# A change to a kernel

A Trainium2 kernel in Tile. Each change is traced through the code before it is run; then its result is given, and at the end why.

## The inputs

The reference program's inputs, by name, type and shape:

~~~text
L0_attn_x: float32 [8, 256, 128]
L0_attn_in_w: float32 [256, 128]
L0_attn_in_b: float32 [256]
L0_attn_conv_w: float32 [256, 1, 4]
L0_attn_conv_b: float32 [256]
L0_attn_xp_w: float32 [32, 256]
L0_attn_xp_b: float32 [32]
L0_attn_out_w: float32 [128, 16]
L0_attn_out_b: float32 [128]
L0_ffn_w1_w: float32 [512, 128]
L0_ffn_w1_s: float32 [512]
L0_ffn_w2_w: float32 [512, 128]
L0_ffn_w2_s: float32 [512]
L0_ffn_h1_w: float32 [512, 512]
L0_ffn_h1_s: float32 [512]
L0_ffn_h2_w: float32 [512, 512]
L0_ffn_h2_s: float32 [512]
L0_ffn_w3_w: float32 [128, 512]
L0_ffn_w3_s: float32 [128]
L1_attn_wq: float32 [128, 1024]
L1_attn_wk: float32 [128, 1024]
L1_attn_wv: float32 [128, 1024]
L1_attn_wo: float32 [1024, 128]
L1_attn_W1: float32 [16, 64, 64]
L1_attn_b1: float32 [16, 1, 64]
L1_attn_theta: float32 [16, 64, 1]
L1_attn_theta_bias: float32 [16, 1, 1]
L1_attn_alpha: float32 [64]
L1_attn_gamma: float32 [16, 1, 64]
L1_attn_beta: float32 [16, 1, 64]
L1_ffn_gate_w: float32 [8, 128]
L1_ffn_gate_b: float32 [8]
L1_ffn_w1: float32 [8, 128, 512]
L1_ffn_b1: float32 [8, 512]
L1_ffn_w2: float32 [8, 512, 128]
L1_ffn_b2: float32 [8, 128]
L1_ffn_sw1: float32 [128, 512]
L1_ffn_sb1: float32 [512]
L1_ffn_sw2: float32 [512, 128]
L1_ffn_sb2: float32 [128]
~~~

## The kernel

This version passes the check below. Parts that the changes do not touch are left out, as marked.

~~~python
from contextlib import ExitStack
import numpy as np
import concourse.bacc as bacc
import concourse.bass as bass
import concourse.tile as tile
from concourse import mybir
from concourse._compat import with_exitstack
from concourse.bass_utils import run_bass_kernel_spmd
from concourse.masks import make_identity
F32 = mybir.dt.float32
AF = mybir.ActivationFunctionType
ALU = mybir.AluOpType
AX = mybir.AxisListType
P = 128
B, S, D = 8, 256, 128
NS = 16
DI = 256
FF = 512
NX = 3 * NS
H, HD, K = 16, 64, 64
HH = H // 2
NCH = S // K
NBP = B // 2
HC = H * HD
E = 8
NE = E + 1
TB = NBP * P
NT = NCH * NBP
NJ = 2 * B * S // P + E - 1
GJ = 3
NG = NJ // GJ
CAP = B * S + P
NXG = E * CAP + (NJ - 2 * B * S // P) * P
ROW = D + 2
SLOTS = (5, 2, 1, 4, 0, 3)
EARLY, ROUTE = 6, 5
AT_SILU, AT_SILU_1, AT_XP = 7, 10, 11
FFN = ((0, 2), (1, 11), (2, 16), (3, 3), (4, 4))
SHARED = ((4, 3), (5, 4), (14, 4), (15, 2), (16, 3))
ROUTED = ((6, 5), (7, 4), (8, 6), (9, 5), (10, 4), (11, 6), (12, 5), (13, 3), (14, 2))
RESULTS = ((15, 2), (16, 4), (17, 2))
C_EW2, C_EB1, C_EB2 = FF, 2 * FF, 2 * FF + 4
NEW = C_EB2 + D
I32 = mybir.dt.int32
C_INB, C_CW, C_CB = 0, 2, 10
C_W1S, C_W2S, C_H1S, C_H2S = 12, 16, 20, 24
C_ALPHA, C_INVK, C_XPB = 28, 29, 30
NCOL = C_XPB + 1
R_B1, R_BE = 0, HC
R_G, R_TH = 0, HC
@with_exitstack
def tile_two_layers(ctx: ExitStack, tc: tile.TileContext, t: dict, out: bass.AP):
    nc = tc.nc
    const = ctx.enter_context(tc.tile_pool(name="const", bufs=1))
    small = ctx.enter_context(tc.tile_pool(name="small", bufs=2))
    ps1 = ctx.enter_context(tc.tile_pool(name="ps1", bufs=4, space=bass.MemoryType.PSUM))
    ps2 = ctx.enter_context(tc.tile_pool(name="ps2", bufs=2, space=bass.MemoryType.PSUM))
    side = {}
    side_ctx = ExitStack()
    side["ffn"] = side_ctx.enter_context(tc.tile_pool(name="ffn", bufs=1, side="right"))
    def bank(name):
        return ps1.tile([P, 512], F32, tag="bank", name=name)
    def two_banks(name):
        return ps2.tile([P, 2, 512], F32, tag="two", name=name)
    def resident(name, shape):
        return const.tile(shape, F32, tag=name, name=name)
    def resident_i(name, shape):
        return const.tile(shape, I32, tag=name, name=name)
    def load(name, shape, pool=const):
        sb = pool.tile(shape, F32, tag=name, name=name)
        nc.sync.dma_start(out=sb, in_=t[name])
        return sb
# ... lines 73 to 104 left out
    x1 = [resident(f"x1_{n}", [P, NBP, D]) for n in range(NCH)]
# ... lines 106 to 110 left out
    def transfer(**what):
        ins = nc.gpsimd.indirect_dma_start(**what).ins
        tc.add_manual_dep(
            ins, turn[0].name,
            mybir.DependencyInfo(mybir.DependencyClass.NoSync, mybir.DependencyReason.DATA),
            reason="in turn",
        )
        return ins
    def rsqrt(dst, src, scale, eps, width):
        v = small.tile([P, H], F32, tag="rs_v", name="rs_v")
        nc.gpsimd.tensor_scalar(v[:, :width], src, scale, eps, ALU.mult, ALU.add)
        turn[:] = [nc.gpsimd.tensor_tensor(dst, v[:, :width], neg_half[:, :width], ALU.pow).ins]
    pending = []
    def later(f):
        pending.append(f)
    def flush():
        now, pending[:] = pending[:], []
        for f in now:
            f()
    def flush_all():
        while pending:
            flush()
    def ln_stats(src):
        st = small.tile([P, NBP, 6], F32, tag="ln_st", name="ln_st")
        mv = small.tile([P, NBP, 2], F32, tag="ln_mv", name="ln_mv")
        for i in range(NBP):
            nc.vector.bn_stats(st[:, i, :], src[:, i, :])
        for i in range(NBP):
            nc.vector.bn_aggr(mv[:, i, :], st[:, i, :])
        rstd = small.tile([P, NBP], F32, tag="ln_r", name="ln_r")
        rsqrt(rstd, mv[:, :, 1], 1.0, 1e-5, NBP)
        return mv, rstd
    def ln_apply_T(src, stats, xn, dstT):
        mv, rstd = stats
        pt = bank("ln_pt").rearrange("p (i q) -> p i q", i=NBP)
        for i in range(NBP):
            nc.vector.tensor_scalar(
                xn[:, i, :], src[:, i, :], mv[:, i, 0:1], rstd[:, i : i + 1], ALU.subtract, ALU.mult
            )
            nc.tensor.transpose(pt[:, i, :], xn[:, i, :], ident)
        nc.scalar.copy(dstT, pt)
# ... lines 152 to 157 left out
    def empty_rows(pool):
        rows = pool.tile([P, ROW], F32, tag="empty", name="empty", bufs=1)
        nc.gpsimd.memset(rows, 0.0)
        nc.gpsimd.memset(rows[:, D : D + 1], float(2 * B * S))
        nc.gpsimd.memset(rows[:, D + 1 : ROW], -1.0)
        return rows
    slot = resident_i("slot", [P, NT, 2])
    second = resident("second", [P, NT])
    nc.gpsimd.iota(
        second.bitcast(I32), [[P, NT]], base=B * S, channel_multiplier=1
# ... lines 168 to 174 left out
    ready = []
    def scatter(tt, k, rows):
        ins = transfer(
            out=xg_dram,
            out_offset=bass.IndirectOffsetOnAxis(ap=slot[:, tt, k : k + 1], axis=0),
            in_=rows,
            in_offset=None,
        )
        tc.declare_no_dep(ins, group="scatter", reason="distinct rows")
        tc.add_to_no_dep_group("scatter", ins)
    def ffn_steps(n):
        s = {}
        def first(m):
            if m == 0:
                s["g"] = ffn.tile([P, 4, TB], F32, tag="g", name="g", bufs=2)
# ... lines 190 to 194 left out
            gs = ffn.tile([P, TB], F32, tag="gs", name="gs", bufs=2)
# ... lines 196 to 201 left out
        def hidden(w, c, src, dst, m):
            if m == 0:
                s[dst] = ffn.tile([P, 4, TB], F32, tag="g", name=dst, bufs=2)
            pm = bank("pm")
            for k in range(4):
                nc.tensor.matmul(
                    pm, lhsT=w[:, k, m * P : (m + 1) * P], rhs=s[src][:, k, :],
                    start=(k == 0), stop=(k == 3),
                )
            nc.scalar.activation(s[dst][:, m, :], pm, AF.Gelu, scale=cols[:, c + m : c + m + 1])
        def mix(half):
            if half == 0:
                s["po"] = bank("po0")
            for bp in (2 * half, 2 * half + 1):
                for k in range(4):
                    nc.tensor.matmul(
                        s["po"][:, bp * D : (bp + 1) * D], lhsT=s["g2"][:, k, bp * P : (bp + 1) * P],
                        rhs=w3[:, k, :], start=(bp == 0 and k == 0), stop=False,
                    )
        def join():
            nc.tensor.matmul(
                s["po"], lhsT=ysp[:, n].rearrange("p x k -> p (x k)"),
                rhs=out_w.rearrange("p b d -> p (b d)"), start=False, stop=True,
            )
            later(residual)
        def last():
            mix(1)
            join()
        def residual():
            nc.vector.tensor_tensor(
                x1[n], x1[n], s["po"].rearrange("p (b d) -> p b d", b=NBP), ALU.add
            )
            s["stats"] = ln_stats(x1[n])
            later(norm)
        def norm():
            s["row"] = const.tile([P, NBP, ROW], F32, tag="xn1", name="xn1")
            s["xn"] = s["row"][:, :, 0:D]
            ln_apply_T(x1[n], s["stats"], s["xn"], xnT[n])
            nc.gpsimd.tensor_copy(s["row"][:, :, D], second[:, mine])
            nc.gpsimd.tensor_tensor(x1[n], x1[n], kc[:, None, :].to_broadcast([P, NBP, D]), ALU.add)
            later(gates)
        def gates():
            s["pg"] = bank("pg")[:, : NBP * (E + H)].rearrange("p (b c) -> p b c", b=NBP)
            for bp in range(NBP):
                nc.tensor.matmul(s["pg"][:, bp, :], lhsT=xnT[n][:, bp, :], rhs=gw, start=True, stop=True)
            later(scores)
        def scores():
            sg = small.tile([P, NBP, E + H], F32, tag="sg", name="sg")
            nc.vector.tensor_tensor(
                sg, s["pg"], gb[:, None, :].to_broadcast([P, NBP, E + H]), ALU.add
            )
            nc.scalar.activation(sg, sg, AF.Sigmoid)
            later(lambda: rates(sg))
        def rates(sg):
            nc.vector.tensor_scalar(eta[:, n], sg[:, :, E : E + H], te, None, ALU.mult)
            s["s"] = sg[:, :, 0:E]
            work = const.tile([P, 7, NBP * E], F32, tag="rt", name="rt")
            s["w"] = [work[:, i, :] for i in range(7)]
            choose(0)
            later(lambda: choose(1))
        def t_e(ap):
            return ap.rearrange("p (t e) -> p t e", e=E)
        def e_t(ap):
            return ap.rearrange("p (e t) -> p e t", e=E)
        mine = slice(n * NBP, (n + 1) * NBP)
        def choose(k):
# ... lines 268 to 274 left out
            mr = small.tile([P, NBP], F32, tag="tk_mr", name="tk_mr") if k else s["row"][:, :, D + 1]
# ... lines 276 to 286 left out
        def find_slots():
# ... lines 288 to 297 left out
            slot_f = small.tile([P, NBP, 2], F32, tag="slot_f", name="slot_f")
# ... lines 299 to 313 left out
    with (
        tc.tile_pool(name="l0", bufs=1) as l0, tc.tile_pool(name="l0b", bufs=2) as l0b,
        tc.manual_schedule(engines=by_hand),
    ):
        out_b = l0.tile([P, D], F32, tag="out_b", name="out_b")
# ... lines 319 to 323 left out
        xp_w = l0.tile([P, 2, 64], F32, tag="xp_w", name="xp_w")
# ... lines 325 to 327 left out
        w3s = l0.tile([P, D], F32, tag="w3s", name="w3s")
        nc.sync.dma_start(out=w3s, in_=t["w3s"].partition_broadcast(P))
        out_w = ffn.tile([P, NBP, D], F32, tag="out_w", name="out_w")
# ... lines 331 to 333 left out
        wk = load("wk", [P, HC])
        rows_g = l0.tile([P, 2 * HC], F32, tag="rows_g", name="rows_g")
# ... lines 336 to 340 left out
        wo = load("wo", [P, HH, D])
# ... lines 342 to 347 left out
        hp = [l0b.tile([P, B, S + 3], F32, tag="hp", name="hp") for half in range(2)]
        for half in range(2):
            nc.gpsimd.memset(hp[half][:, :, 0:3], 0.0)
        ysp = ffn.tile([P, NCH, 2, K], F32, tag="ysp", name="ysp")
        nc.gpsimd.memset(ysp, 0.0)
        def layernorm0(n, stats):
            xn = l0b.tile([P, NBP, D], F32, tag="ln_xn", name="ln_xn")
            ln_apply_T(x1[n], stats, xn, xnT[n])
            nc.gpsimd.tensor_tensor(
                x1[n], x1[n], out_b[:, None, :].to_broadcast([P, NBP, D]), ALU.add
            )
        hs = []
        def project_in(half):
            for n in range(NCH):
                ph = bank("ph")
                nc.tensor.matmul(
                    ph, lhsT=in_w[:, half * P : (half + 1) * P], rhs=xnT[n], start=True, stop=True
                )
                nc.scalar.activation(
                    hp[half][:, :, 3 + n * K : 3 + (n + 1) * K],
                    ph.rearrange("p (b k) -> p b k", b=B),
                    AF.Identity,
                    bias=cols[:, C_INB + half : C_INB + half + 1],
                )
        def convolve(half):
            hc = l0.tile([P, B, S], F32, tag=f"hc_{half}", name=f"hc_{half}")
# ... lines 374 to 404 left out
        def behind_convolution(ins):
            tc.add_manual_dep(
                ins.ins, convolved.name,
                mybir.DependencyInfo(mybir.DependencyClass.Sync, mybir.DependencyReason.DATA),
                reason="memory",
            )
        for step in steps[4:AT_SILU]:
# ... lines 412 to 418 left out
        xpT = l0b.tile([P, B, S + 3], F32, tag="hp", name="xpT")
# ... lines 420 to 435 left out
        ab = l0.tile([P, 3, S], F32, tag="ab", name="ab")
        nc.sync.dma_start(
            out=ab, in_=xp_dram.rearrange("x b (s w) t -> (x b s) w t", w=3)
        )
        behind = NXG - E * CAP
        nc.sync.dma_start(
            out=xg_dram[E * CAP :, :].rearrange("(j p) d -> p j d", p=P),
            in_=empty[:, None, :].to_broadcast([P, behind // P, ROW]),
        )
        for step in steps[AT_XP:12]:
# ... lines 446 to 449 left out
        th = rows_g[:, R_TH : R_TH + HC]
        nc.vector.tensor_tensor(th, th, wk, ALU.mult)
        nc.vector.tensor_reduce(
            gw[:, E : E + H], th.rearrange("p (h d) -> p h d", h=H), AX.X, ALU.add
# ... lines 454 to 460 left out
        gam2 = resident("gam2", [P, H, HD])
        behind_convolution(nc.gpsimd.tensor_tensor(wv, wv, wk, ALU.subtract))
        nc.gpsimd.tensor_tensor(wv, wv, rows_g[:, R_G : R_G + HC], ALU.mult)
        behind_convolution(nc.gpsimd.tensor_tensor(gam2, gam, gam, ALU.mult))
        behind_convolution(nc.gpsimd.tensor_tensor(beta, beta, gam, ALU.mult))
        bpad = l0.tile([P, HH, P], F32, tag="bpad", name="bpad")
        behind_convolution(nc.gpsimd.tensor_copy(bpad, headT[:, 1, :].unsqueeze(2).to_broadcast([P, HH, P])))
        B0 = rows_b[:, R_B1 : R_B1 + HC].rearrange("p (h d) -> p h d", h=H)
        def centre(src, groups):
            m = small.tile([P, H], F32, tag="cmean", name="cmean")[:, :groups]
            nc.vector.tensor_reduce(m, src, AX.X, ALU.add)
            nc.vector.tensor_scalar(m, m, 1.0 / HD, None, ALU.mult)
            nc.vector.tensor_tensor(
                src, src, m.unsqueeze(2).to_broadcast([P, groups, HD]), ALU.subtract
            )
        centre(W0, HH)
        centre(B0, H)
        nc.scalar.activation(ab[:, 1], ab[:, 1], AF.Silu)
        nc.scalar.activation(ab[:, 0], ab[:, 0], AF.Exp)
        nc.scalar.activation(ab[:, 0], ab[:, 0], AF.Exp, scale=-1.0)
        nc.vector.tensor_tensor(ab[:, 1], ab[:, 1], ab[:, 2], ALU.mult)
        ys = l0.tile([P, S], F32, tag="ys", name="ys")
        nc.vector.tensor_tensor_scan(ys, ab[:, 0], ab[:, 1], 0.0, ALU.mult, ALU.add)
        for par in range(2):
            q = slice(par * 64, par * 64 + 64)
            nc.vector.tensor_copy(ysp[q, :, par, :], ys[q, :].rearrange("p (n k) -> p n k", n=NCH))
        for step in steps[12:14]:
            step()
        ffn1 = ffn_steps(1)
        pf = bank("pf")
        for hp_ in range(HH):
            nc.tensor.matmul(
                pf[:, 0:D], lhsT=wqT[:, hp_, :], rhs=wo[:, hp_, :], start=(hp_ == 0), stop=(hp_ == HH - 1)
            )
        wqo = resident("wqo", [P, D])
        nc.scalar.copy(wqo, pf[:, 0:D])
        pf2 = bank("pf2")[:, 0:D]
        for hp_ in range(HH):
            nc.tensor.matmul(
                pf2, lhsT=bpad[:, hp_, :], rhs=wo[:, hp_, :], start=(hp_ == 0), stop=(hp_ == HH - 1)
            )
        steps[14]()
        nc.vector.scalar_tensor_tensor(kc, shared_w[:, C_EB2:NEW], 0.1, pf2, ALU.mult, ALU.add)
        flush()
        ffn1[0]()
        nc.vector.tensor_tensor(
            wo, wo, headT[:, 0, :].unsqueeze(2).to_broadcast([P, HH, D]), ALU.mult
        )
        ffn1[1]()
        flush()
        for step in ffn1[2:EARLY]:
            step()
            flush()
        flush_all()
    l1 = ctx.enter_context(tc.tile_pool(name="l1", bufs=1, reuse_waits="tile"))
    l1b = ctx.enter_context(tc.tile_pool(name="l1b", bufs=2, reuse_waits="tile"))
    def open_moe():
        side_ctx.close()
        side["moe"] = ctx.enter_context(tc.tile_pool(name="moe", bufs=2, side="right", reuse_waits="tile"))
# ... lines 520 to 523 left out
    def routing_steps():
        r = {}
        def work(name):
            return side["moe"].tile([P, NEW], F32, tag="ew", name=name, bufs=4)
        def constants():
# ... lines 529 to 536 left out
            r["tiles"] = w[:, 100 : 100 + E]
            r["last"] = w[:, 110 : 110 + E]
            r["row"] = w[:, 120 : 120 + NJ]
            r["first"] = w[:, 160 : 160 + NJ]
            r["past"] = w[:, 200 : 200 + NJ * E].rearrange("p (j e) -> p j e", e=E)
            r["full"] = w[:, 520 : 520 + E * NT].rearrange("p (e t) -> p e t", e=E)
        def tiles():
            n_tiles, last, past = r["tiles"], r["last"], r["past"]
            nc.vector.tensor_copy(taken, free)
            for e in range(E):
                reg = nc.sync.value_load(taken[0:1, e : e + 1], min_val=0, max_val=NXG - P)
                ins = nc.sync.dma_start(out=xg_dram[bass.ds(reg, P), :], in_=r["empty"]).ins
                tc.declare_no_dep(ins, group="scatter", reason="distinct rows")
                tc.add_to_no_dep_group("scatter", ins)
            nc.vector.tensor_tensor(last, free, room, ALU.subtract)
            nc.vector.tensor_tensor(
                r["full"], last.unsqueeze(2).to_broadcast([P, E, NT]),
                r["count128"][:, None, :].to_broadcast([P, E, NT]), ALU.is_gt,
            )
            nc.vector.tensor_reduce(n_tiles, r["full"], AX.X, ALU.add)
            nc.vector.tensor_tensor_scan(last, all_ones[:, 0:E], n_tiles, 0.0, ALU.mult, ALU.add)
            nc.vector.tensor_tensor(
                past, last[:, None, :].to_broadcast([P, NJ, E]),
                r["count"][:, :, None].to_broadcast([P, NJ, E]), ALU.is_le,
            )
# ... lines 562 to 565 left out
        def rows():
            past, first, row = r["past"], r["first"], r["row"]
            nc.vector.tensor_tensor(
                past, past, r["tiles"][:, None, :].to_broadcast([P, NJ, E]), ALU.mult
            )
            nc.vector.tensor_reduce(first, past, AX.X, ALU.add)
            nc.vector.tensor_tensor(first, r["count"], first, ALU.subtract)
            nc.vector.tensor_scalar(first, first, float(P), None, ALU.mult)
            nc.vector.scalar_tensor_tensor(first, row, float(CAP // P), first, ALU.mult, ALU.add)
            nc.vector.tensor_copy(xrow, first)
        def results():
            nc.vector.tensor_scalar(
                tile_rank, r["row"], -1.0 / P, float(E), ALU.mult, ALU.add
            )
            load_first_tiles()
        def weights():
            tot = small.tile([P, NT], F32, tag="tk_tot", name="tk_tot")
            nc.vector.tensor_tensor(tot, wgt[:, :, 0], wgt[:, :, 1], ALU.add)
            nc.vector.tensor_scalar(tot, tot, 1e-6, None, ALU.add)
            nc.vector.reciprocal(tot, tot)
            nc.vector.tensor_tensor(wgt, wgt, tot.unsqueeze(2).to_broadcast([P, NT, 2]), ALU.mult)
        return [constants, tiles, rows, results, weights]
    def shared_steps(n, half):
        held = {}
        pairs = slice(2 * half, 2 * half + 2)
        def first():
            held["hid"] = side["moe"].tile([P, 4, 2 * P], F32, tag="hid", name="hid", bufs=1)
            for i in range(2):
# ... lines 594 to 600 left out
                for j in range(2):
                    m = 2 * i + j
                    nc.scalar.activation(
                        held["hid"][:, m, :], pm[:, j, :], AF.Gelu,
                        bias=shared_w[:, C_EB1 + m : C_EB1 + m + 1],
                    )
        def second():
            py = bank("py")[:, : 2 * D]
            for i in range(2):
                for m in range(4):
                    nc.tensor.matmul(
                        py[:, i * D : (i + 1) * D], lhsT=held["hid"][:, m, i * P : (i + 1) * P],
                        rhs=shared_w[:, C_EW2 + m * D : C_EW2 + (m + 1) * D],
                        start=(m == 0), stop=(m == 3),
                    )
            x = x1[n][:, pairs, :]
            later(
                lambda: nc.vector.scalar_tensor_tensor(
                    x, py.rearrange("p (b d) -> p b d", b=2), 0.1, x, ALU.mult, ALU.add
                )
            )
        return [first, second]
    ew, xg, xgT, hidden, ysum, unsummed, ats = {}, {}, {}, {}, {}, [], {}
    def expert_weights(j):
        if j < NJ:
            w = side["moe"].tile([P, NEW], F32, tag="ew", name=f"ew_{j}", bufs=4)
            r = nc.sync.value_load(wrow[0:1, j : j + 1], min_val=0, max_val=E * P)
            nc.sync.dma_start(out=w, in_=t["moe_w"][bass.ds(r, P), :])
            ew[j] = w
    def routed_tokens(g):
        if g < NG:
            xg[g] = side["moe"].tile([P, GJ, ROW], F32, tag="xg", name="xg", bufs=3)
            for i in range(GJ):
                j = g * GJ + i
                r = nc.sync.value_load(xrow[0:1, j : j + 1], min_val=0, max_val=NXG - P)
                nc.sync.dma_start(out=xg[g][:, i, :], in_=xg_dram[bass.ds(r, P), :])
    def routed_tokens_T(g):
        if g < NG:
            pt = bank("pxg")[:, : GJ * P].rearrange("p (j q) -> p j q", j=GJ)
            src = xg.pop(g)
            for j in range(GJ):
                nc.tensor.transpose(pt[:, j, :], src[:, j, 0:D], ident)
            ats[g] = side["moe"].tile([P, GJ], I32, tag="ats", name="ats", bufs=3)
            def places():
                first = small.tile([P, GJ], F32, tag="first", name="first")
                nc.vector.tensor_tensor(
                    first, src[:, :, D + 1], tile_rank[:, g * GJ : (g + 1) * GJ], ALU.is_equal
                )
                nc.vector.scalar_tensor_tensor(
                    ats[g], first, -float(B * S), src[:, :, D], ALU.mult, ALU.add
                )
            later(places)
            xgT[g] = side["moe"].tile([P, GJ, P], F32, tag="xgT", name="xgT")
            nc.scalar.copy(xgT[g], pt)
    def routed_first(j):
        w = ew[j]
        ph = bank("phd")
        hid = side["moe"].tile([P, 4, P], F32, tag="rhid", name="rhid")
# ... lines 659 to 669 left out
    def routed_second(j):
        w = ew[j]
        hid = hidden.pop(j)
        py = bank("pyr")[:, :D]
        for m in range(4):
            nc.tensor.matmul(
                py, lhsT=hid[:, m, :], rhs=w[:, C_EW2 + m * D : C_EW2 + (m + 1) * D],
                start=(m == 0), stop=(m == 3),
            )
        unsummed.append((j, py))
    def routed_sums():
        for j, py in unsummed:
            g, i = divmod(j, GJ)
            if i == 0:
                ysum[g] = side["moe"].tile([P, GJ, D], F32, tag="ys", name="ys", bufs=3)
            nc.vector.tensor_tensor(ysum[g][:, i, :], py, ew.pop(j)[:, C_EB2:NEW], ALU.add)
            ready.append(lambda g=g, i=i: scatter_results(g, i))
        unsummed.clear()
    def scatter_results(g, i):
        ins = transfer(
            out=y_dram, out_offset=bass.IndirectOffsetOnAxis(ap=ats[g][:, i : i + 1], axis=0),
            in_=ysum[g][:, i, :], in_offset=None, bounds_check=2 * B * S - 1, oob_is_err=False,
        )
        tc.declare_no_dep(ins, group="results", reason="distinct rows")
        tc.add_to_no_dep_group("results", ins)
    def load_first_tiles():
        routed_tokens(0)
        for j in range(3):
            expert_weights(j)
        routed_tokens(1)
# ... lines 700 to 707 left out
        if j % GJ == 1:
            routed_tokens_T(j // GJ + 1)
        if j + 1 < NJ:
            routed_first(j + 1)
        if j < NJ:
            routed_second(j)
    def result_steps(n, k):
        held = {}
        def fetch():
            if n < NCH - 1:
                y = side["moe"].tile([P, NEW], F32, tag="ew", name="yc", bufs=4)[:, 0 : NBP * D]
            else:
                y = side["moe"].tile([P, NBP * D], F32, tag="rhid", name="yc")
            held["y"] = y.rearrange("p (b d) -> p b d", b=NBP)
            row = k * B * S + n * TB
            nc.sync.dma_start(
                out=held["y"], in_=y_dram[row : row + TB, :].rearrange("(b p) d -> p b d", p=P)
            )
        def weigh():
            for bp in range(NBP):
                nc.scalar.activation(
                    held["y"][:, bp, :], held["y"][:, bp, :], AF.Copy,
                    scale=wgt[:, n * NBP + bp, k : k + 1],
                )
        def add():
            nc.vector.tensor_tensor(x1[n], x1[n], held["y"], ALU.add)
        return fetch, weigh, add
    Wst = [l1.tile([P, 2, HH, HD], F32, tag=f"W_{bp}", name=f"W_{bp}") for bp in range(NBP)]
    Bst = [l1.tile([P, H, HD], F32, tag=f"B_{bp}", name=f"B_{bp}") for bp in range(NBP)]
    def heads(ap):
        return ap.rearrange("p (h d) -> p h d", h=H)
    ALL = slice(0, H)
    HALVES = (slice(0, HH), slice(HH, H))
    def pairs_of(heads):
        return slice(heads.start // 2, heads.stop // 2)
    def full(ap):
        return ap.rearrange("p a b -> p (a b)")
    def project(xT, w, name):
        pp = two_banks(name)
        for j in range(2):
            nc.tensor.matmul(pp[:, j, :], lhsT=xT, rhs=w[:, j * 512 : (j + 1) * 512], start=True, stop=True)
        return heads(full(pp))
    def transpose_pairs(src, name, bufs=2, heads=ALL, held=None):
        if held is None:
            held = [
                two_banks(f"p{name}").rearrange("p b (h q) -> p b h q", h=HH),
                l1b.tile([P, HH, P], F32, tag=name, name=name, bufs=bufs),
            ]
        pt, dst = held
        part = pairs_of(heads)
        for hp in range(part.start, part.stop):
            for b in range(2):
                rb = slice(b * 64, b * 64 + 64)
                nc.tensor.transpose(
                    pt[:, b, hp, :], src[rb, 2 * hp : 2 * hp + 2, :].rearrange("p a c -> p (a c)"),
                    ident[rb, rb],
                )
        nc.scalar.copy(dst.rearrange("p h (b q) -> p b h q", b=2)[:, :, part], pt[:, :, part])
        return held
    queries = {}
    def query_pairs(c, h0):
        if c not in queries:
            queries[c] = l1b.tile([P, HH, 2 * P], F32, tag="xqT", name="xqT")
        n, half = divmod(c, 2)
        pq = full(two_banks("pq")).rearrange("p (h q) -> p h q", q=2 * P)
        for i in range(HH // 2):
            nc.tensor.matmul(
                pq[:, i, :], lhsT=wq[:, (h0 + i) * P : (h0 + i + 1) * P],
                rhs=xnT[n][:, 2 * half : 2 * half + 2, :], start=True, stop=True,
            )
        nc.scalar.copy(queries[c][:, h0 : h0 + HH // 2, :], pq)
    def apply_W(xT, t0, W, name, stop=True):
        pz = two_banks(name)
        z4 = pz.rearrange("p a (h d) -> p a h d", h=HH)
        opened = []
        for hp in range(HH):
            for b in range(2):
                for a in range(2):
                    ra, rb = slice(a * 64, a * 64 + 64), slice(b * 64, b * 64 + 64)
                    ins = nc.tensor.matmul(
                        z4[rb, a, hp, :], lhsT=xT[ra, hp, t0 + b * 64 : t0 + b * 64 + 64],
                        rhs=W[ra, hp, :] if W is W0 else W[ra, b, hp, :],
                        start=stop or hp == 0, stop=stop,
                    ).ins
                    if hp == HH - 1:
                        opened.append(ins)
        return z4, opened
    def add_bias(dst, z4, bias):
        by_pair = "p (h a) d -> p h a d"
        nc.vector.tensor_tensor(
            dst.rearrange(by_pair, a=2), z4.rearrange("p a h d -> p h a d"),
            bias.rearrange(by_pair, a=2), ALU.add,
        )
    def per_head(ap):
        return ap.unsqueeze(2).to_broadcast([P, ap.shape[1], HD])
    def square(z, heads=ALL, sq=None):
        if sq is None:
            sq = l1b.tile([P, H, HD], F32, tag="scr", name="sq")
        nc.scalar.activation(sq[:, heads], z[:, heads], AF.Square)
        return sq
    def variance(sq, heads=ALL, v=None):
        if v is None:
            v = small.tile([P, H], F32, tag="var", name="var")
        nc.vector.tensor_reduce(v[:, heads], sq[:, heads], AX.X, ALU.add)
        return v
    def inverse_std(sq):
        v = variance(sq)
        r = small.tile([P, H], F32, tag="rstd", name="rstd")
        rsqrt(r, v, 1.0 / HD, 1e-6, H)
        return r
    class Unit:
        def __init__(self, u):
            self.u = u
            self.n, self.bp = divmod(u, NBP)
            self.opened = []
        def old(self):
            return (W0, B0) if self.n == 0 else (Wst[self.bp], Bst[self.bp])
        def keys(self):
            self.xk = l1b.tile([P, H, HD], F32, tag="xk", name="xk", bufs=3)
            nc.scalar.copy(self.xk, project(xnT[self.n][:, self.bp, :], wk, "pk"))
        def keys_T(self):
            _, self.xkT = transpose_pairs(self.xk, "xkT", bufs=1)
        def queries(self, early):
            if early == (self.n == NCH - 1):
                query_pairs(self.u // 2, HH // 2 * (self.u % 2))
        def project_target(self):
            self.pv = project(xnT[self.n][:, self.bp, :], wv, "pv")
        def target(self):
            self.t = l1b.tile([P, H, HD], F32, tag="u", name="u", bufs=1)
            nc.vector.tensor_tensor(self.t, beta, self.pv, ALU.subtract)
        def apply_keys(self):
            self.z4, _ = apply_W(self.xkT, 0, self.old()[0], "pz")
        def states(self):
            self.xh = l1b.tile([P, H, HD], F32, tag="xh", name="xh")
            add_bias(self.xh, self.z4, self.old()[1])
            self.sq = square(self.xh)
        def states_std(self):
            self.r = inverse_std(self.sq)
        def normalise(self, parts=(ALL,)):
            self.er = small.tile([P, H], F32, tag="er", name="er")
            self.g = l1b.tile([P, H, HD], F32, tag="gx", name="gx")
            self.s12 = small.tile([P, 2, H], F32, tag="s12", name="s12")
            for k in parts:
                xh, g = self.xh[:, k], self.g[:, k]
                nc.vector.tensor_tensor(xh, xh, per_head(self.r[:, k]), ALU.mult)
                if k is parts[0]:
                    nc.vector.tensor_tensor(self.er, self.r, eta[:, self.n, self.bp, :], ALU.mult)
                nc.gpsimd.tensor_tensor(g, xh, gam2[:, k], ALU.mult)
                turn[:] = [nc.gpsimd.tensor_tensor(g, g, self.t[:, k], ALU.add).ins]
        def means(self, k=ALL):
            xh, g, s12 = self.xh[:, k], self.g[:, k], self.s12[:, :, k]
            nc.vector.tensor_reduce(s12[:, 0], g, AX.X, ALU.add)
            scr = l1b.tile([P, H, HD], F32, tag="scr", name="scr")[:, k]
            nc.vector.tensor_tensor(scr, g, xh, ALU.mult)
            nc.vector.tensor_reduce(s12[:, 1], scr, AX.X, ALU.add)
            nc.vector.tensor_tensor(s12, s12, per_hd[:, :, k], ALU.mult)
        def gradient(self, k=ALL):
            xh, g = self.xh[:, k], self.g[:, k]
            nc.vector.tensor_tensor(xh, xh, per_head(self.s12[:, 1, k]), ALU.mult)
            nc.vector.tensor_tensor(g, g, xh, ALU.subtract)
            nc.vector.tensor_tensor(g, g, per_head(self.s12[:, 0, k]), ALU.subtract)
            ins = nc.vector.tensor_tensor(g, g, per_head(self.er[:, k]), ALU.mult).ins
            for before in self.opened:
                tc.add_manual_dep(
                    ins, before.name,
                    mybir.DependencyInfo(mybir.DependencyClass.Sync, mybir.DependencyReason.DATA),
                    reason="one bank",
                )
        def cross(self):
            if self.n < NCH - 1:
                return
            pa = two_banks("pa")
            a4 = pa.rearrange("p a (h q) -> p a h q", h=HH)
            q, t0 = queries[self.u // 2], self.u % 2 * P
            for hp in range(HH):
                for b in range(2):
                    for a in range(2):
                        ra, rb = slice(a * 64, a * 64 + 64), slice(b * 64, b * 64 + 64)
                        nc.tensor.matmul(
                            a4[rb, a, hp, :], lhsT=self.xkT[ra, hp, b * 64 : b * 64 + 64],
                            rhs=q[ra, hp, t0 + b * 64 : t0 + b * 64 + 64], start=True, stop=True,
                        )
            if self.u % 2:
                at = side["moe"].tile([P, HC], F32, tag="at", name="at", bufs=1)
            else:
                at = rows_b[:, R_B1 : R_B1 + HC]
            nc.scalar.activation(at, full(pa), AF.Identity, bias=minus_one, scale=-1.0)
            self.at = at.rearrange("p (a h q) -> p a h q", a=2, h=HH)
        def open_queries(self):
            if self.n == NCH - 1:
                self.z4, self.opened = apply_W(
                    queries[self.u // 2], self.u % 2 * P, Wst[self.bp], "pzq", stop=False
                )
        def steps_of_W(self, k=ALL):
            if self.n == NCH - 1:
                part = pairs_of(k)
                for hp in range(part.start, part.stop):
                    for a in range(2):
                        for b in range(2):
                            rb = slice(b * 64, b * 64 + 64)
                            nc.tensor.matmul(
                                self.z4[rb, a, hp, :], lhsT=self.at[rb, a, hp, :],
                                rhs=self.g[rb, 2 * hp + a, :], start=False, stop=(hp == HH - 1),
                            )
                return
            g = self.g
            self.pw = two_banks("pw")
            w4 = self.pw.rearrange("p b (h d) -> p b h d", h=HH)
            for hp in range(HH):
                for a in range(2):
                    for b in range(2):
                        ra, rb = slice(a * 64, a * 64 + 64), slice(b * 64, b * 64 + 64)
                        nc.tensor.matmul(
                            w4[ra, b, hp, :], lhsT=self.xk[rb, 2 * hp + a, :], rhs=g[rb, 2 * hp + a, :],
                            start=True, stop=True,
                        )
            self.w4 = w4
            self.pb = two_banks("pb")
            for j in range(2):
                nc.tensor.matmul(
                    self.pb[:, j, :], lhsT=block_ones, rhs=full(g[:, j * HH : (j + 1) * HH, :]),
                    start=True, stop=True,
                )
        def update(self):
            if self.n == NCH - 1:
                return
            W, b = self.old()
            if self.n == 0:
                W = W0[:, None].to_broadcast([P, 2, HH, HD])
            nc.vector.tensor_tensor(Wst[self.bp], W, self.w4, ALU.subtract)
            nc.vector.tensor_tensor(Bst[self.bp], b, heads(full(self.pb)), ALU.subtract)
        def apply_queries(self):
            if self.n < NCH - 1:
                self.z4, _ = apply_W(queries[self.u // 2], self.u % 2 * P, Wst[self.bp], "pzq")
        def outputs(self, parts=(ALL,)):
            if parts is HALVES:
                self.o = l1b.tile([P, H, HD], F32, tag="xk", name="o", bufs=3)
            else:
                self.o = l1b.tile([P, H, HD], F32, tag="o", name="o", bufs=1)
            self.sq = None
            for k in parts:
                add_bias(self.o[:, k], self.z4[:, :, pairs_of(k)], Bst[self.bp][:, k])
                self.sq = square(self.o, k, self.sq)
        def outputs_std(self):
            self.r = inverse_std(self.sq)
        def last_tables(self):
            root = small.tile([P, 1], F32, tag="root", name="root", bufs=1)
            nc.scalar.activation(root, self.g[:, H - 1, 0:1], AF.Sqrt, bias=root_eps, scale=0.0)
        def last_std(self):
            v = None
            for k in HALVES:
                v = variance(self.sq, k, v)
            self.r = small.tile([P, H], F32, tag="rstd", name="rstd")
            nc.scalar.activation(self.r, v, AF.Sqrt, scale=1.0 / HD, bias=root_eps)
            nc.vector.reciprocal(self.r, self.r)
        def normalise_outputs(self, k=ALL):
            nc.vector.tensor_tensor(self.o[:, k], self.o[:, k], per_head(self.r[:, k]), ALU.mult)
        def outputs_T(self, k=ALL):
            self.oT = transpose_pairs(self.o, "oT", bufs=1, heads=k, held=getattr(self, "oT", None))
        def open_mix(self):
            self.po = bank("po1")[:, :D]
            nc.tensor.matmul(
                self.po, lhsT=xnT[self.n][:, self.bp, :], rhs=wqo, start=True, stop=False
            )
        def mix_heads(self, k=ALL):
            part = pairs_of(k)
            for hp in range(part.start, part.stop):
                nc.tensor.matmul(
                    self.po, lhsT=self.oT[1][:, hp, :], rhs=wo[:, hp, :], start=False,
                    stop=(hp == HH - 1),
                )
        def residual(self):
            x = x1[self.n][:, self.bp, :]
            nc.vector.tensor_tensor(x, x, self.po, ALU.add)
    units = NCH * NBP
    fill = {u: [] for u in range(units + 2)}
    gets = dict(RESULTS)
    steps = ffn1[EARLY:] + ffn_steps(2) + ffn_steps(3)
    for turn_u, k in FFN:
        fill[turn_u] += [steps.pop(0) for _ in range(k)]
    fill[ROUTE - 1] += [open_moe]
    route = routing_steps()
    shared = [step for n in range(NCH) for half in range(2) for step in shared_steps(n, half)]
    for turn_u, k in SHARED:
        fill[turn_u] += [shared.pop(0) for _ in range(k)]
    fill[ROUTE] += route
    routed = [lambda j=j: routed_step(j) for j in range(NJ + 1)]
    for turn_u, k in ROUTED:
        fill[turn_u] += [routed.pop(0) for _ in range(k)]
    results = [result_steps(n, k) for n in range(NCH) for k in range(2)]
    fetched = []
    ctx.enter_context(tc.manual_schedule(engines={mybir.EngineType.DVE}))
    live = {0: Unit(0)}
    live[0].keys()
    live[0].keys_T()
    live[0].queries(early=False)
    live[0].apply_keys()
    for u in range(units - 1):
        new = Unit(u + 1) if u + 1 < units else None
        if new:
            live[u + 1] = new
        z, g, o = live.get(u), live.get(u - 1), live.pop(u - 2, None)
        todo = fill[u]
        def transfers(k):
            for _ in range(min(k, len(ready))):
                ready.pop(0)()
        slots = [0] * len(SLOTS)
        for k in range(len(todo)):
            slots[SLOTS[k % len(SLOTS)]] += 1
        def filler():
            flush()
            for _ in range(slots.pop(0)):
                flush()
                todo.pop(0)()
        while fetched:
            fetched.pop(0)()
        if z:
            z.states()
# ... lines 1026 to 1028 left out
        if g:
            g.means()
        filler()
        if new:
            new.keys_T()
        if z:
            z.states_std()
        transfers(3)
        if z:
            z.project_target()
            z.target()
        if o:
            o.normalise_outputs()
        filler()
        if new:
            new.queries(early=False)
        if o:
            o.outputs_T()
        if g:
            g.open_queries()
            g.gradient()
        filler()
        if o:
            o.open_mix()
            o.mix_heads()
        if z:
            z.normalise()
        transfers(3)
        if g:
            g.steps_of_W()
        if o:
            o.residual()
        filler()
        if g:
# ... lines 1063 to 1069 left out
        if g:
            g.outputs()
        filler()
        if g:
            g.outputs_std()
        transfers(2)
        for _ in range(gets.get(u, 0)):
            fetch, weigh, add = results.pop(0)
            fetch()
            weigh()
            fetched.append(add)
    o, g, z = live[units - 3], live[units - 2], live[units - 1]
    first, second = HALVES
    weighed, added = [], []
    def last_filler(u, k):
        for _ in range(min(k, len(fill[u]))):
            fill[u].pop(0)()
    def get(k):
        for _ in range(min(k, len(results))):
            fetch, weigh, add = results.pop(0)
            fetch()
            weighed.append(weigh)
            added.append(add)
    def weigh(k):
        for _ in range(min(k, len(weighed))):
            weighed.pop(0)()
    def put(k):
        for _ in range(min(k, len(added))):
            added.pop(0)()
    results = [results[k] for k in (0, 1, 2, 3, 6, 7, 4, 5)]
    flush_all()
    ctx.enter_context(
        tc.manual_schedule(
            engines={mybir.EngineType.DVE, mybir.EngineType.PE, mybir.EngineType.Activation}
        )
    )
    u = units - 1
    z.states()
    z.cross()
    g.open_queries()
    g.means()
    last_filler(u, 1)
    z.states_std()
    transfers(3)
    z.project_target()
    g.gradient()
    last_filler(u, 1)
    z.target()
    flush()
    o.normalise_outputs()
    g.steps_of_W()
    o.outputs_T()
    z.normalise(HALVES)
    transfers(len(ready))
    get(6)
    g.outputs()
    flush()
    z.open_queries()
    o.open_mix()
    o.mix_heads()
    last_filler(u, len(fill[u]))
    u += 1
    z.means(first)
    g.outputs_std()
    z.gradient(first)
    last_filler(u, 1)
    z.steps_of_W(first)
    o.residual()
    flush()
    z.means(second)
    z.gradient(second)
    last_filler(u, 1)
    weigh(2)
    put(1)
    z.steps_of_W(second)
    g.normalise_outputs()
    g.outputs_T()
    z.outputs(HALVES)
    z.last_tables()
    put(1)
    flush()
    get(2)
    z.last_std()
    g.open_mix()
    g.mix_heads()
    weigh(2)
    put(1)
    last_filler(u, len(fill[u]))
    z.open_mix()
    z.normalise_outputs(first)
    weigh(2)
    z.outputs_T(first)
    z.normalise_outputs(second)
    z.outputs_T(second)
    put(1)
    g.residual()
    weigh(2)
    flush_all()
    put(4)
    z.mix_heads(first)
    z.mix_heads(second)
    for n in range(NCH - 1):
        nc.sync.dma_start(out=out[n], in_=x1[n])
    nc.sync.dma_start(out=out[NCH - 1][:, 0 : NBP - 1, :], in_=x1[NCH - 1][:, 0 : NBP - 1, :])
    z.residual()
    nc.sync.dma_start(out=out[NCH - 1][:, NBP - 1, :], in_=x1[NCH - 1][:, NBP - 1, :])
def _f(a):
    return np.ascontiguousarray(np.asarray(a))
def _by_tile(x):
    return _f(x.reshape(NBP, 2, NCH, K, D).transpose(2, 1, 3, 0, 4).reshape(NCH, P, NBP, D))
def _chunks(v):
    return v.reshape(-1, P).T
def _layouts(i):
    i = {k: np.asarray(v) for k, v in i.items()}
# ... lines 1184 to 1195 left out
    cols = np.concatenate(
        [
            _chunks(i[a + "in_b"]), conv_w, _chunks(i[a + "conv_b"]),
            _chunks(i[f + "w1_s"]), _chunks(i[f + "w2_s"]), _chunks(i[f + "h1_s"]), _chunks(i[f + "h2_s"]),
            np.tile(i[q + "alpha"], 2)[:, None], np.tile(inv_k, 2)[:, None], xp_b[:, None],
# ... lines 1201 to 1206 left out
    def k_major(w):
        return w.reshape(-1, P, w.shape[-1]).transpose(1, 0, 2)
# ... lines 1209 to 1219 left out
    laid = {
# ... lines 1221 to 1235 left out
        "wq": i[q + "wq"],
        "wk": i[q + "wk"],
        "wv": i[q + "wv"],
        "wo": i[q + "wo"].reshape(HH, P, D).transpose(1, 0, 2),
        "wqT": k_major(i[q + "wq"].T),
        "headT": np.stack([i[q + k].reshape(HH, P).T for k in ("gamma", "beta")], axis=1),
# ... lines 1242 to 1246 left out
def kernel(**inputs):
    arrays = _layouts(inputs)
    nc = bacc.Bacc("TRN2", target_bir_lowering=False, num_devices=1)
    t = {
        k: nc.dram_tensor(f"in_{k}", v.shape, mybir.dt.from_np(v.dtype), kind="ExternalInput").ap()
        for k, v in arrays.items()
    }
    out = nc.dram_tensor("out", (NCH, P, NBP, D), F32, kind="ExternalOutput").ap()
# ... lines 1255 to 1257 left out
    y = r.results[0]["out"]
    return _f(y.reshape(NCH, 2, K, NBP, D).transpose(3, 1, 0, 2, 4).reshape(B, S, D))
~~~

## The check

Each version is built for the chip and then run in the instruction-level simulator with its race detector on. The run must end, and the outputs must be finite and agree with the reference within bounds. A version can fail by a data race, a semaphore race, a deadlock, NaN or inf, wrong values, a read of memory that it has not written, or a refusal by the build. The simulator fills memory that was never written with NaN and refuses most reads of bytes that still belong to an earlier tile. Tile gives a tile its slot at its first write; tiles of one tag take their slots in the order in which the code first writes them, while other ready work may be reordered; a deadlock over slots is found when the kernel is built.

## Change 1, to the kernel above

~~~diff
--- before.py
+++ after.py
@@ -747,13 +747,10 @@
         for j in range(2):
             nc.tensor.matmul(pp[:, j, :], lhsT=xT, rhs=w[:, j * 512 : (j + 1) * 512], start=True, stop=True)
         return heads(full(pp))
-    def transpose_pairs(src, name, bufs=2, heads=ALL, held=None):
-        if held is None:
-            held = [
-                two_banks(f"p{name}").rearrange("p b (h q) -> p b h q", h=HH),
-                l1b.tile([P, HH, P], F32, tag=name, name=name, bufs=bufs),
-            ]
-        pt, dst = held
+    def transpose_pairs(src, name, bufs=2, heads=ALL, dst=None):
+        pt = two_banks(f"p{name}").rearrange("p b (h q) -> p b h q", h=HH)
+        if dst is None:
+            dst = l1b.tile([P, HH, P], F32, tag=name, name=name, bufs=bufs)
         part = pairs_of(heads)
         for hp in range(part.start, part.stop):
             for b in range(2):
@@ -763,7 +760,7 @@
                     ident[rb, rb],
                 )
         nc.scalar.copy(dst.rearrange("p h (b q) -> p b h q", b=2)[:, :, part], pt[:, :, part])
-        return held
+        return dst
     queries = {}
     def query_pairs(c, h0):
         if c not in queries:
@@ -826,7 +823,7 @@
             self.xk = l1b.tile([P, H, HD], F32, tag="xk", name="xk", bufs=3)
             nc.scalar.copy(self.xk, project(xnT[self.n][:, self.bp, :], wk, "pk"))
         def keys_T(self):
-            _, self.xkT = transpose_pairs(self.xk, "xkT", bufs=1)
+            self.xkT = transpose_pairs(self.xk, "xkT", bufs=1)
         def queries(self, early):
             if early == (self.n == NCH - 1):
                 query_pairs(self.u // 2, HH // 2 * (self.u % 2))
@@ -843,7 +840,7 @@
             self.sq = square(self.xh)
         def states_std(self):
             self.r = inverse_std(self.sq)
-        def normalise(self, parts=(ALL,)):
+        def normalise(self, parts=(ALL,), between=None):
             self.er = small.tile([P, H], F32, tag="er", name="er")
             self.g = l1b.tile([P, H, HD], F32, tag="gx", name="gx")
             self.s12 = small.tile([P, 2, H], F32, tag="s12", name="s12")
@@ -851,6 +848,8 @@
                 xh, g = self.xh[:, k], self.g[:, k]
                 nc.vector.tensor_tensor(xh, xh, per_head(self.r[:, k]), ALU.mult)
                 if k is parts[0]:
+                    if between:
+                        between()
                     nc.vector.tensor_tensor(self.er, self.r, eta[:, self.n, self.bp, :], ALU.mult)
                 nc.gpsimd.tensor_tensor(g, xh, gam2[:, k], ALU.mult)
                 turn[:] = [nc.gpsimd.tensor_tensor(g, g, self.t[:, k], ALU.add).ins]
@@ -963,7 +962,7 @@
         def normalise_outputs(self, k=ALL):
             nc.vector.tensor_tensor(self.o[:, k], self.o[:, k], per_head(self.r[:, k]), ALU.mult)
         def outputs_T(self, k=ALL):
-            self.oT = transpose_pairs(self.o, "oT", bufs=1, heads=k, held=getattr(self, "oT", None))
+            self.oT = transpose_pairs(self.o, "oT", bufs=1, heads=k, dst=getattr(self, "oT", None))
         def open_mix(self):
             self.po = bank("po1")[:, :D]
             nc.tensor.matmul(
@@ -973,7 +972,7 @@
             part = pairs_of(k)
             for hp in range(part.start, part.stop):
                 nc.tensor.matmul(
-                    self.po, lhsT=self.oT[1][:, hp, :], rhs=wo[:, hp, :], start=False,
+                    self.po, lhsT=self.oT[:, hp, :], rhs=wo[:, hp, :], start=False,
                     stop=(hp == HH - 1),
                 )
         def residual(self):
@@ -1114,60 +1113,58 @@
     z.project_target()
     g.gradient()
     last_filler(u, 1)
-    z.target()
-    flush()
-    o.normalise_outputs()
+    z.normalise(HALVES, z.target)
     g.steps_of_W()
-    o.outputs_T()
-    z.normalise(HALVES)
     transfers(len(ready))
     get(6)
+    flush()
     g.outputs()
-    flush()
     z.open_queries()
-    o.open_mix()
-    o.mix_heads()
+    o.normalise_outputs()
+    o.outputs_T()
     last_filler(u, len(fill[u]))
     u += 1
     z.means(first)
     g.outputs_std()
     z.gradient(first)
+    o.open_mix()
+    o.mix_heads()
     last_filler(u, 1)
     z.steps_of_W(first)
-    o.residual()
-    flush()
+    weigh(2)
     z.means(second)
     z.gradient(second)
     last_filler(u, 1)
-    weigh(2)
+    z.last_tables()
+    z.steps_of_W(second)
+    o.residual()
+    flush()
+    z.outputs(HALVES)
     put(1)
-    z.steps_of_W(second)
+    z.last_std()
     g.normalise_outputs()
     g.outputs_T()
-    z.outputs(HALVES)
-    z.last_tables()
-    put(1)
-    flush()
-    get(2)
-    z.last_std()
     g.open_mix()
-    g.mix_heads()
-    weigh(2)
-    put(1)
-    last_filler(u, len(fill[u]))
-    z.open_mix()
     z.normalise_outputs(first)
-    weigh(2)
     z.outputs_T(first)
     z.normalise_outputs(second)
     z.outputs_T(second)
+    g.mix_heads()
+    last_filler(u, len(fill[u]))
     put(1)
-    g.residual()
+    get(2)
     weigh(2)
-    flush_all()
-    put(4)
+    put(2)
+    flush()
+    weigh(2)
+    z.open_mix()
     z.mix_heads(first)
     z.mix_heads(second)
+    g.residual()
+    flush_all()
+    put(2)
+    weigh(2)
+    put(2)
     for n in range(NCH - 1):
         nc.sync.dma_start(out=out[n], in_=x1[n])
     nc.sync.dma_start(out=out[NCH - 1][:, 0 : NBP - 1, :], in_=x1[NCH - 1][:, 0 : NBP - 1, :])
~~~

### Trace

1. The hunks, in order.
 - `transpose_pairs`: the PSUM tile (tag `two`, `ps2`, 2 slots) is now taken on every call. Only the SBUF `dst` can be carried over.
 - `keys_T`, `outputs_T`, `mix_heads`: they follow the new return value (`self.oT` is the SBUF tile, tag `oT`, `bufs=1`).
 - `normalise`: a `between` callback runs after the first half's `xh` multiply.
 - Tail: `z.target` moves into `z.normalise`. `o.normalise_outputs`/`o.outputs_T` move behind `g.outputs` and `z.open_queries`. `o.open_mix`/`o.mix_heads`, `o.residual`, `last_tables`, `weigh`, `put`, `get(2)`, `g.mix_heads`, `g.residual` and the flushes also move. The tags involved include `two`, `bank`, `o`, `oT`, `xk`, `ew`, `rhid`.

2. Which units are these? `units = NCH * NBP` = 16 and the loop runs u = 0..14. It pops `live[u - 2]`, the last being unit 12. So `o` = 13, `g` = 14, `z` = 15, and `n` = 3 for all three. At u = 14 the loop calls `g.outputs()` for unit 13. Unit 13's `normalise_outputs` and `outputs_T` would come in a trip u = 15, which does not run, so both are left to the tail.

3. `transpose_pairs` with halves. `z.outputs_T(first)` finds no `oT`, so `dst` is made. `z.outputs_T(second)` passes the same `dst` with a new `pt`. Each call writes `pt[:, b, hp, :]` for hp 0..3 or 4..7, and `nc.scalar.copy(... [:, :, part], pt[:, :, part])` reads just those. Is any unwritten part read? No: the two parts of `dst` together cover hp 0..7 before `z.mix_heads`. `self.oT[:, hp, :]` is [P, P], the shape that `self.oT[1][:, hp, :]` gave. This closes.

4. `between`. `z.normalise(HALVES, z.target)` multiplies `xh[:, 0:8]`, then runs `z.target`, which writes `self.t` from `beta` and `self.pv`. Only then does `nc.gpsimd.tensor_tensor(g, g, self.t[:, k], ALU.add)` read it. Both halves read `t` after that write. Unit 14's `t` (tag `u`, one slot) was last read by its own `normalise` in the loop. GpSimd reads SBUF only, as before. Closed by the position of `between()` ahead of the GpSimd lines.

5. Results bookkeeping. The order is n0, n0, n1, n1, n3, n3, n2, n2. `get(6)` fills four `ew` slots and two `rhid` slots. `weigh(2)` and two `put(1)` finish n0 before `get(2)` needs two `ew` slots again. The `weigh` calls sum to 2+2+2+2 = 8 and the `put` calls to 1+1+2+2+2 = 8. Each `put` follows its `weigh`. This closes.

6. Tag `oT`, one slot. Unit 15's first copy into `oT` is now coded before `g.mix_heads()`, which still reads unit 14's `oT`. Does this lock? The Activation copy waits for `g.mix_heads` on PE. Ahead of that on PE stand the two halves of z's transposes. They need `two` slots, and unit 14's own copy frees one of those without waiting on z's copy. With `z.outputs` done, the other slot is free as well. So PE reaches `g.mix_heads` with no need of z's copy, and this point alone closes.

7. Tag `o`. `outputs` with default parts takes `l1b.tile([P, H, HD], F32, tag="o", name="o", bufs=1)`; the HALVES form uses tag `xk`. So units 13 and 14 share one slot and unit 15 does not. The diff leaves this line alone. Unit 13's tile was written in the loop at u = 14, before the tail. Its remaining accessors are `nc.vector.tensor_tensor(self.o[:, k], self.o[:, k], per_head(self.r[:, k]), ALU.mult)` and the PE transposes of `o.outputs_T()`.
 Before the change, these came ahead of `g.outputs()`. After it the tail reads `g.outputs()`, `z.open_queries()`, `o.normalise_outputs()`, `o.outputs_T()`.
 Can unit 14's first write get the slot? `add_bias(self.o[:, k], ...)` on VectorE must wait until unit 13's tile is released, hence for `o.normalise_outputs` and the transposes.

8. VectorE order. The tail is under `tc.manual_schedule(engines={DVE, PE, Activation})`, and the loop before it already had DVE. In code order the VectorE stream holds unit 14's `add_bias` first and unit 13's `normalise_outputs` after it. The Trainium skill's PSUM page calls the VectorE queue strict FIFO, so an instruction held at its head keeps the later one from starting. `add_bias` waits for `normalise_outputs`, which stands behind it on the same queue. That is a cycle.

9. Would it dissolve if VectorE work could be reordered? The `two` tag answers this. Unit 14's `pzq` is opened by `g.open_queries()` and is read last by `g.outputs()`, so it holds one of the two slots. `pv` of unit 15 holds the other until `z.target`. Next in code order, `z.open_queries()` takes that slot for unit 15's `pzq`, which stays until `z.outputs(HALVES)`. Then `o.outputs_T()` asks for a `two` slot for its `pt`. The first slot to come free is unit 14's, by `g.outputs()`; but `g.outputs()` waits for the `o` slot, and that waits for the transposes of `o.outputs_T()`. Unit 15's `pzq` is no way out: `z.outputs` needs `z.steps_of_W(second)`, which follows those transposes on PE. So a second cycle exists, over PSUM slots, if first writes keep code order within the tag.

10. Remaining places, briefly.
 - Tag `bank`, four slots: the tail's sequence is `py` (step 11 of `shared`), the `pm` tiles, `po1` of unit 13, `py` (step 13), `pm` tiles again, `po1` of unit 14, `py`, `po1` of unit 15. Step 11's `py` is freed by the flush before `g.outputs`. The allocation of `pm` is in left-out lines of `shared_steps`, so its exact count is not formed here.
 - `z.last_tables` reads `self.g[:, H - 1, 0:1]`, written by `z.gradient(second)` just before, so it reads real data.
 - `x1[3]`: the final store of columns 0..2 follows `o.residual`, `g.residual` and all `put` calls in code order, and `z.residual` writes column 3 before its own store.

11. Weighing. The fault of steps 7 and 8 is certain: one `o` slot, whose next writer is placed on VectorE ahead of the old tile's last VectorE accessor. Step 9 gives a cycle that does not rest on VectorE order. No earlier race or bad read was found, and a cycle over slots is met while the kernel is built, before any value is computed. The forecast is a deadlock on unit 14's first write of tag `o`.

Verdict before the run: it deadlocks (chance of passing: 3 in 100).

### Result

The version deadlocked.

~~~text
DeadlockException: Deadlock detected!
Tile yc_6638 (needed by I-6639, InstDMACopy from kernel.py::723) is waiting for a slot of tag 'ew' of pool 'moe' (bufs=4); all of that tag's slots are held by yc_6394, yc_6396, yc_6398, yc_6400.
Tile o_6407 (needed by I-6408, InstTensorTensor from kernel.py::794) is waiting for a slot of tag 'o' (without tag= or offset=, a tile's tag is its name) of pool 'l1b' (bufs=1); all of that tag's slots are held by o_6221.
If the tiles on a line above must be live at the same time, raise bufs= for their tag or give some of them another tag.
  line 1252, in kernel: with tile.TileContext(nc) as tc:
~~~

## Trying a fix

Steps 7 and 8 found it: `o_6407` is unit 14's tile at `add_bias`, and `o_6221` is unit 13's, the only slot of tag `o`. `yc_6638` follows, since the adds freeing `ew` stand behind. Unit 14 needs another slot; tag `xk` has three of this shape.

~~~diff
--- before.py
+++ after.py
@@ -940,5 +940,5 @@
                 self.z4, _ = apply_W(queries[self.u // 2], self.u % 2 * P, Wst[self.bp], "pzq")
         def outputs(self, parts=(ALL,)):
-            if parts is HALVES:
+            if parts is HALVES or self.u == units - 2:
                 self.o = l1b.tile([P, H, HD], F32, tag="xk", name="o", bufs=3)
             else:
~~~

Unit 14's `o` now takes an `xk` slot. Units 13 to 15 read their `xk` last in `keys_T`, because `steps_of_W` returns early at n = 3, so three slots carry two outputs and no space is added. `g.outputs` can then free `pzq` for unit 13's transposes. Tags `two`, `oT`, `rstd`, `scr` and `ew` also recount without a cycle. The left-out allocation of `pm` in `bank` is the main remaining risk. Chance of passing: 88 in 100.

The patched version passed the check.

The run confirms that moving unit 14's tile to tag `xk` ends the deadlock and that no second fault shows, including over `bank`, whose count the forecast left open on unprinted lines; the patched version was not run on a chip. The patch cures the fault and keeps every reordering of the change. It gives up one `xk` slot to unit 14's output. Putting `o.normalise_outputs()` and `o.outputs_T()` back ahead of `g.outputs()` is another place to mend, not run, at the cost of that part of the change.

## Why change 1 failed

The slot rule decides it: the check's text says that Tile gives a tile its slot at its first write, and with `bufs=1` that write waits until every access to the old tile is done. `tc.manual_schedule` holds VectorE to code order, so the scheduler cannot lift the old tile's last multiply over the waiting write. Before the change, `o.normalise_outputs()` and `o.outputs_T()` both came ahead of `g.outputs()`, and that order protected the slot.

On a chip. The build stops while the instructions are being ordered, so no program exists and nothing reaches a chip.

The trace in hindsight. Steps 7 and 8 decided it, and they hold. Recounted: units 13, 14 and 15 in step 2; eight `weigh` and eight `put` in step 5; shared steps 11 to 15 in step 10. The message's `ew` line was not foreseen; step 5 closes on code order, which the `o` cycle keeps from being reached. Step 9's second cycle, over tag `two`, is not in the message. It too passes through the wait for the `o` slot, and the patched version, which keeps `z.open_queries()` ahead of `o.outputs_T()`, passes once that wait is gone. Step 10 left the `bank` count open on left-out lines of `shared_steps`; the deadlock did not settle it, but the patched version's pass shows no cycle there in this order.

To carry over. When calls are reordered under a manual schedule, check for each tag, whatever its number of slots, that a new tile's first write does not stand, on its engine's ordered stream, ahead of an access to the old tile whose slot it needs. Across engines the code order may be the other way round, as for `oT` in step 6, as long as no chain of waits leads from the old tile's last accesses back to that write.
